# A change to a kernel

A Trainium2 kernel in raw Bass. Each change is traced through the code before it is run; then its result is given, and at the end why.

## The inputs

The reference program's inputs, by name, type and shape:

~~~text
x: float32 [1, 128, 512]
ctx_2048: float32 [1, 12544, 512]
L0_xattn_q_w: float32 [512, 512]
L0_xattn_q_b: float32 [512]
L0_xattn_k_w: float32 [512, 512]
L0_xattn_k_b: float32 [512]
L0_xattn_v_w: float32 [512, 512]
L0_xattn_v_b: float32 [512]
L0_xattn_k_img_w: float32 [512, 512]
L0_xattn_k_img_b: float32 [512]
L0_xattn_v_img_w: float32 [512, 512]
L0_xattn_v_img_b: float32 [512]
L0_xattn_o_w: float32 [512, 512]
L0_xattn_o_b: float32 [512]
L0_xattn_norm_q_w: float32 [512]
L0_xattn_norm_k_w: float32 [512]
L0_xattn_norm_k_img_w: float32 [512]
L0_attn_wq_codes: float32 [512, 2048]
L0_attn_wq_scales: float32 [16, 2048]
L0_attn_bq: float32 [2048]
L0_attn_wk_codes: float32 [512, 2048]
L0_attn_wk_scales: float32 [16, 2048]
L0_attn_bk: float32 [2048]
L0_attn_wv_codes: float32 [512, 2048]
L0_attn_wv_scales: float32 [16, 2048]
L0_attn_bv: float32 [2048]
L0_attn_wo_codes: float32 [2048, 512]
L0_attn_wo_scales: float32 [64, 512]
L0_attn_bo: float32 [512]
L0_ffn_gate_w: float32 [32, 512]
L0_ffn_gate_bias: float32 [32]
L0_ffn_w1: float32 [32, 512, 256]
L0_ffn_w2: float32 [32, 256, 512]
L0_ffn_w3: float32 [32, 512, 256]
L0_ffn_shared_gate: float32 [512, 512]
L0_ffn_shared_up: float32 [512, 512]
L0_ffn_shared_down: float32 [512, 512]
~~~

## The kernel

This version passes the check below. Parts that the changes do not touch are left out, as marked.

~~~python
import concourse.bass as bass
from concourse import mybir
from contextlib import ExitStack
F32 = mybir.dt.float32
F32R = mybir.dt.float32r
ALU = mybir.AluOpType
ACT = mybir.ActivationFunctionType
AX = mybir.AxisListType
P = 128
D = 512
DC = D // P
NH, HD = 16, 32
HC = P // HD
NK = 12544
IMG = 257
GK = 512
GT = GK // P
IT = 3
CD = DC // 2
NPOS = 7
TXT0 = IMG - 1
NG = 1 + (NK - TXT0) // GK
# ... lines 23 to 27 left out
QB = 32
# ... lines 29 to 38 left out
def program(nc, t, out):
    ctx = ExitStack()
    with ctx:
# ... lines 42 to 44 left out
        def sb(name, off, shape, dt=F32):
# ... lines 46 to 58 left out
        q_rows = sb("q_rows", 56 * KB, [P, 4, D])
# ... lines 60 to 77 left out
        kb = [sb(f"kb{i}", at * KB, [P, D]) for i, at in enumerate((168, 170, 60))]
        KB_OF = (0, 1, 2, 1)
        squares = sb("squares", 172 * KB, [P, D])
        NP = 4
        p_sb = [sb(f"p{i}", (176 + 2 * i) * KB, [P, GK]) for i in range(NP)]
        PT_AT = (184, 186, 188, 174, 198, 200, 202, 204)
        NPT = len(PT_AT)
        pt_sb = [sb(f"pt{i}", at * KB, [P, GK]) for i, at in enumerate(PT_AT)]
        k_bias = [sb(f"k_bias{i}", at * KB, [P, D]) for i, at in enumerate((200, 190))]
# ... lines 87 to 99 left out
        k_ss, k_r = small[:, c:c + GT], small[:, c + GT:c + 2 * GT]
# ... lines 101 to 104 left out
        zero_col, ln_eps, rms_eps, minus_half = (small[:, i:i + 1] for i in range(208, 212))
        one_col, rstd_neg = small[:, 221:222], small[:, 222:223]
        k_t, r_t = small[:, 212:212 + GT], small[:, 220:221]
        wo = sb("wo", 144 * KB, [P, DC, D])
        xnt = kb[1]
        TA = 3 * P
        ln_x, ln_xt, q_sq = pt_sb[0], pt_sb[1], sb("q_sq", 202 * KB, [P, D])
        q_thrice = [sb(f"q_thrice{i}", at * KB, [P, NH, NST * HD]) for i, at in enumerate((104, 184))]
        qf, qn = sb("q_biased", 192 * KB, [P, D]), sb("q_normed", 174 * KB, [P, D])
        p_tail = sb("p_tail", 176 * KB, [P, NP, GK])[:, :, IMG:]
        QKV = "qkv"
        NWT = SH
        NW = 4 * NWT
        W_STEP, W_FIRST = 3, 2
        codes = [sb(f"codes{i}", (96 + 2 * i) * KB, [P, D]) for i in range(2)]
        code_scale = sb("code_scale", 100 * KB, [P, D])
# ... lines 121 to 158 left out
        score, sc, gw = (rt[:, i, :] for i in range(3))
# ... lines 160 to 165 left out
        ps = [ctx.enter_context(nc.psum_tensor(f"ps{i}", [P, 512], F32)) for i in range(8)]
        ps_a, ps_t, ps_pt, ps_o = ps[0:2], ps[2], (ps[3], ps[7]), ps[4]
# ... lines 168 to 182 left out
        e_qh, e_qt, e_qst, e_qlo = semaphore("q_scaled"), semaphore("q_transposed"), semaphore("q_stacked"), semaphore("q_low_stacked")
# ... lines 184 to 189 left out
        e_sum, e_ahi, e_ab = semaphore("key_sums"), semaphore("block_hi"), semaphore("block_split")
# ... lines 191 to 194 left out
        e_kb, e_sq, e_r, e_kn = semaphore("k_biased"), semaphore("k_squared"), semaphore("k_rms"), semaphore("k_normed")
        e_kt, e_khi, e_klo, e_v = semaphore("k_transposed"), semaphore("kt_hi"), semaphore("kt_lo"), semaphore("v_stored")
        e_stk = [[semaphore(f"keys_stacked{i}_{j}") for j in range(HC)] for i in range(2)]
# ... lines 198 to 209 left out
        e_cl = [semaphore(f"codes_loaded{i}") for i in range(2)]
# ... lines 211 to 234 left out
        def rows_of(ap):
            return ap.partition_broadcast(P)
# ... lines 237 to 239 left out
        UNROLL = 6
        def steps(eng, step):
            for s in range(NG + 2):
                step(eng, s, s % UNROLL)
        W_SLOT = (6, 5, 2, 3, 4, 6)
        IMAGE_TILES = ((0, 1), (1, 1), (2, GT - IT + 1))
        def parts(s, loop):
            return (loop or 1 <= s < NG), (loop or s + 1 < NG), (loop or 1 <= s <= NG), (loop or s >= 2)
        NPROD = NPOS * 3 * CD
        SLOTS = NH // 2
# ... lines 250 to 256 stand in the diff
            return (*ps_s, *ps_a)[h % 4] if draining(s, h) else ps_s[h % NS]
        def behind(g, h, lag):
            return (g, h - lag) if h >= lag else (g - 1, h - lag + NH)
        def stored_by_dve(g, h):
            return h in (BY_DVE if g < NG - 2 else BY_DVE_LAST)
# ... lines 262 to 274 left out
        def tile_of(array, i):
            return array[i:i + 1] if isinstance(i, int) else array[bass.ds(i, 1)]
        @block.sync
        def _(eng):
            def load_weight(i):
                eng.dma_start(stage[i][:, :, :], wview(t[W_NAMES[i] + "_wt"])).then_inc(e_w[i], 16)
            def load(g, p):
                at = p * CD * P
                first = TXT0 + (g - 1) * GK + at if isinstance(g, int) else bass.ds(g * GK + (TXT0 - GK + at), CD * P)
                keys = slice(first, first + CD * P) if isinstance(g, int) else first
                eng.dma_start(cx[:, :, at:at + CD * P], cxt[:, :, keys]).then_inc(e_c[p], 16)
            def stack(p, image):
                keys = slice(0, IMG + 1 if image else GK)
                for j in range(HC):
                    for r, part in enumerate((kt_hi, kt_lo, kt_hi)):
                        eng.dma_start(stk[r * HD:(r + 1) * HD, p * NH // 2 + j:(p + 1) * NH // 2:HC, keys].bitcast(F32),
                                      part[j * HD:(j + 1) * HD, CD * p:CD * (p + 1), keys].bitcast(F32)).then_inc(e_stk[p][j], 16)
# ... lines 292 to 298 left out
            load(1, 0)
            load_weight(2)
            load_weight(3)
            load(1, 1)
            def pass_codes(s, k, m, loop):
                i = s * W_STEP + (k - W_FIRST * W_STEP)
                if not loop and not 0 <= i <= NW:
                    return
                b = (m + k) % 2
                if loop or i >= 1:
                    eng.wait_ge(e_cm, i)
                    eng.dma_start(tile_of(scaled, i - 1).rearrange("o p f -> p (o f)"), codes[1 - b][:, :]).then_inc(e_cs[1 - b], 16)
                if not loop and i == NW:
                    return
# ... lines 313 to 321 stand in the diff
                    if not loop and s == 1:
                        eng.wait_ge(e_wlo, 7)
                        eng.wait_ge(e_pp, NPOS)
                    else:
                        eng.wait_ge(e_qk, (s - 1) * NH)
                    stack(1, not loop and s == 1)
# ... lines 328 to 350 stand in the diff
                    for i, n in enumerate(["o_b", "v_b", "v_img_b"]):
                        eng.dma_start(o_rows[:, i, :], rows_of(t[n])).then_inc(e_orows, 16)
            steps(eng, step)
# ... lines 354 to 358 left out
            eng.wait_ge(e_pp, 2 * (NG - 1) * NPOS)
# ... lines 360 to 363 left out
            eng.wait_ge(e_kt, NG * GT)
            eng.wait_ge(e_v, NG * GT)
            eng.wait_ge(e_pv, (NG - 1) * (NH // HC))
            load_matrix("k")
            eng.wait_ge(e_qk, NG * NH)
            load_matrix("v")
            eng.wait_ge(e_pv, NG * (NH // HC))
# ... lines 371 to 394 left out
        def _(eng):
# ... lines 396 to 412 left out
            def rsqrt(dst, src, eps):
                eng.tensor_tensor(r_t, src, eps, ALU.add).then_inc(e_pool, 1)
# ... lines 415 to 418 left out
            def key_norm(s, j, n):
                eng.wait_ge(e_sq, s * GT + j + 1)
                eng.tensor_tensor(k_t[:, j:j + 1], k_ss[:, j:j + 1], rms_eps, ALU.add).then_inc(e_rt, n)
                eng.wait_ge(e_rt, s * GT + j + 1)
                eng.tensor_tensor(k_r[:, j:j + 1], k_t[:, j:j + 1], minus_half, ALU.pow).then_inc(e_r, n)
# ... lines 424 to 430 stand in the diff
            def image():
                eng.wait_ge(e_var, 1)
                rsqrt(rstd, mv[:, 1:2], ln_eps)
                eng.wait_ge(e_cx0, 16)
                for j, n in IMAGE_TILES:
# ... lines 436 to 438 left out
                    eng.tensor_tensor(img_c_hi[j][:, :, :], img_cx[:, :, part], ones.broadcast_to((P, DC, P)), ALU.mult).then_inc(e_chi, n)
                    eng.wait_ge(e_chi, j + 1)
                    eng.tensor_tensor(img_c_lo[j][:, :, :], img_cx[:, :, part], img_c_hi[j][:, :, :].bitcast(F32), ALU.subtract).then_inc(e_clo, n)
                keys = cx[:, :, 0:2 * P]
                eng.wait_ge(e_c[0], 16)
                eng.wait_ge(e_clo, GT)
                eng.tensor_tensor(pair_hi[:, :, :], keys, ones.broadcast_to((P, DC, 2 * P)), ALU.mult).then_inc(e_ahi, 1)
                eng.wait_ge(e_qsq, 1)
                eng.tensor_scalar(r_t, q_ss, RMS_EPS, float(HD), ALU.add, ALU.mult).then_inc(e_pool, 1)
                n_pool[0] += 1
                eng.wait_ge(e_pool, n_pool[0])
                eng.tensor_tensor(q_r, r_t, minus_half, ALU.pow).then_inc(e_rs, 1)
# ... lines 451 to 460 stand in the diff
                eng.wait_ge(e_wlo, 3)
                eng.wait_ge(e_tt, 2)
                eng.tensor_tensor(b21, b21, t2[:, :, :], ALU.subtract).then_inc(e_tt, 1)
            def image_part():
# ... lines 465 to 467 left out
                eng.tensor_tensor(o3, o3, rl.unsqueeze(2).broadcast_to((P, NH, HD)), ALU.mult).then_inc(e_img, 1)
                for i in (1, 2):
                    eng.wait_ge(e_img, i)
                    eng.tensor_tensor(o_st[0][:, :], o_st[0][:, :], o_rows[:, i, :], ALU.add).then_inc(e_img, 1)
# ... lines 472 to 474 left out
            def step(eng, s, m, loop=False):
                cur, nxt, _, _ = parts(s, loop)
# ... lines 477 to 482 left out
                def free(p, i):
                    if s > 0:
                        eng.wait_ge(e_pp, s * (2 * NPOS) + (NPOS * (p - 1) + i + 1))
                def first_sums(p):
                    eng.wait_ge(e_c[p], s * 16 + 16)
                    if loop or s or p:
                        eng.wait_ge(e_ab, s * (2 * NPOS) + (NPOS * p - 2))
                    eng.tensor_tensor(sum_x[:, :, :], quarter(p, 0, 1), quarter(p, 1, 1), ALU.add).then_inc(e_sum, 1)
                    eng.wait_ge(e_sum, s * 8 + (4 * p - 3))
                    if loop or s or p:
                        eng.wait_ge(e_ab, s * (2 * NPOS) + (NPOS * p - 1))
                    eng.tensor_tensor(sum_y[:, :, :], sum_x[:, :, :], quarter(p, 0, 0), ALU.subtract).then_inc(e_sum, 1)
                def third_sum(p):
                    eng.wait_ge(e_ab, s * (2 * NPOS) + (NPOS * p + 4))
# ... lines 497 to 499 left out
                def split_first(p):
# ... lines 501 to 503 left out
                    eng.tensor_tensor(hi, tile1, ones.unsqueeze(3).broadcast_to((P, 2, CD, P)), ALU.mult).then_inc(e_ahi, 1)
                    eng.wait_ge(e_ahi, s * 12 + (6 * p - 4))
                    eng.tensor_tensor(lo, tile1, hi.bitcast(F32), ALU.subtract).then_inc(e_ab, 2)
                def split(p, i, of, made):
# ... lines 508 to 510 left out
                    eng.tensor_tensor(block(i, 0), of, ones.broadcast_to((P, CD, P)), ALU.mult).then_inc(e_ahi, 1)
                    eng.wait_ge(e_ahi, s * 12 + (6 * p - 5 + i))
                    eng.tensor_tensor(block(i, 1), of, block(i, 0).bitcast(F32), ALU.subtract).then_inc(e_ab, 1)
                if s == 0:
                    image()
                strass = nxt and s > 0
                if strass:
# ... lines 518 to 524 stand in the diff
                    key_norm(s, 2, 1)
# ... lines 526 to 535 stand in the diff
                    first_sums(1)
                if cur:
# ... lines 538 to 543 stand in the diff
                        key_norm(s + 1, 0, 1)
                    if s == 0:
                        last_weight_sum()
                    split(1, 2, sum_y[:, :, :], 2)
                scale_codes(s * W_STEP - (W_FIRST * W_STEP - 1), (m + 1) % 2, loop)
                if nxt:
# ... lines 550 to 554 left out
                    if s == 0:
                        key_norm(1, 0, 1)
# ... lines 557 to 561 left out
                if s in (NG - 1, NG):
# ... lines 563 to 565 left out
                    eng.tensor_tensor(o3, o3, al.unsqueeze(2).broadcast_to((P, NH, HD)), ALU.mult).then_inc(e_osc, 1)
# ... lines 567 to 569 left out
            eng.tensor_tensor(x_again[:, :], x_again[:, :], o_rows[:, 0, :], ALU.add).then_inc(e_xb, 1)
# ... lines 571 to 583 left out
            eng.tensor_scalar(rstd_neg, rstd, -1.0, None, ALU.mult).then_inc(e_rs, 1)
        @block.scalar
        def _(eng):
            copy, exp, square = ACT.Copy, ACT.Exp, ACT.Square
            def split_weight(i):
                if i <= 2:
                    eng.wait_ge(e_w[i], 16)
                if i < 2:
                    eng.activation(img_hi[i][:, :, :], stage[i][:, :, :], copy).then_inc(e_whi, 1)
                elif i == 2:
                    eng.wait_ge(e_wlo, 2)
                    eng.activation(w_t[:, 0:2, 0, :], stage[2][:, :, :].rearrange("p (i c) o -> p i (c o)", i=2), copy).then_inc(e_whi, 1)
                else:
# ... lines 597 to 603 left out
                    if i == 8:
                        eng.wait_ge(e_pp, NPOS)
                    if i > 4:
                        eng.wait_ge(e_tt, (2, 1, 4, 3)[i - 5])
                    eng.activation(w_t[:, W_SLOT[i - 3], 0, :], (b12, b22, t2[:, :, :], t1[:, :, :], b12, b21)[i - 3].rearrange("p c o -> p (c o)"),
                                   copy).then_inc(e_whi, 1)
            def store_row(i):
                eng.wait_ge(e_row, i + 1)
                dst = k_bias[i // 5][:, :] if i in (1, 5) else q_rows[:, (i + 1) // 2 if i < 3 else i - 1, :]
                eng.activation(dst, ROW_BANKS[i][:, :], copy).then_inc(e_rowc, 1)
            eng.wait_ge(e_pool, 4)
            eng.activation(row_sel[:, :, :], row_ones[:, :, :], copy).then_inc(e_rowh, 1)
            eng.wait_ge(e_rowl, 16)
            eng.activation(row_hi[:, :], row_sb[:, :], copy).then_inc(e_rowh, 1)
# ... lines 618 to 620 left out
            eng.activation(ln_xt[:, :], ps_o[:, :], copy).then_inc(e_lnxc, 1)
# ... lines 622 to 624 left out
            def stack_queries(i, lo, hi):
                for c in range(lo, hi):
                    eng.wait_ge(e_qt, i * DC + c + 1)
                    eng.activation(q_st[i][0:NST * HD, c * HC:(c + 1) * HC, :],
                                   ps_q[c][0:NST * HD, :].rearrange("p (j q) -> p j q", j=HC), copy).then_inc(e_qst, 1)
            def square_keys(g, j, n):
                eng.wait_ge(e_kb, g * GT + j + 1)
                if g or j:
                    eng.wait_ge(e_sq, g * GT + j)
                eng.activation(squares[:, :], kb[KB_OF[j]][:, :], square, scale=D ** -0.5,
                               accum_out=k_ss[:, j:j + 1]).then_inc(e_sq, n)
            def scale_keys(g, j, n):
                eng.wait_ge(e_r, g * GT + j + 1)
                eng.activation(kb[KB_OF[j]][:, :], kb[KB_OF[j]][:, :], copy, scale=k_r[:, j:j + 1]).then_inc(e_kn, n)
            def keys_high(g, j, n):
                eng.wait_ge(e_kt, g * GT + j + 1)
                eng.activation(kt_hi[:, :, j * P:(j + 1) * P],
                               ps_t[:, :].rearrange("p (c k) -> p c k", c=DC), copy).then_inc(e_khi, n)
            def image():
                def values(j):
# ... lines 645 to 649 left out
                    eng.activation(v[:, :], ps_a[j % 2][:, :], copy).then_inc(e_v, IMAGE_TILES[j][1])
                split_weight(1)
                eng.wait_ge(e_qb, 1)
                eng.activation(q_sq[:, :], qf[:, :], square, scale=D ** -0.5, accum_out=q_ss).then_inc(e_qsq, 1)
                square_keys(0, *IMAGE_TILES[0])
# ... lines 655 to 662 stand in the diff
                scale_keys(0, *IMAGE_TILES[2])
                keys_high(0, *IMAGE_TILES[1])
                values(0)
                stack_queries(0, 0, DC)
                eng.wait_ge(e_qh, 2)
                eng.activation(q_thrice[1][:, :, :].rearrange("p h (r d) -> p h r d", r=NST),
                               qf[:, :].rearrange("p (h d) -> p h d", h=NH).unsqueeze(2).broadcast_to((P, NH, NST, HD)),
                               copy).then_inc(e_q3, 1)
                keys_high(0, *IMAGE_TILES[2])
# ... lines 672 to 679 left out
            def plain_values(j):
                eng.wait_ge(*((e_pp, NPOS) if j else (e_vp, GT + 1)))
                eng.activation(v_first[1][j][:, :], ps_a[0][:, :], copy).then_inc(e_v, 1)
            def step(eng, s, m, loop=False):
                cur, nxt, score, end = parts(s, loop)
# ... lines 685 to 697 left out
                def store(h, lag):
                    gp, hp = behind(g, h, lag)
                    if not stored_by_dve(gp, hp) and (score if gp == g else end):
                        eng.wait_ge(e_pt, gp * NH + hp + 1)
                        if gp > 0 or hp >= NPT:
                            eng.wait_ge(e_pv, gp * (NH // HC) + (hp - NPT) // HC + 1)
                        n = P * (IT if gp == 0 else GT)
                        eng.activation(pt_sb[hp % NPT][:, 0:n], ps_pt[hp % 2][:, 0:n], copy).then_inc(e_pta, 1)
                def store_product(p, i):
                    dst, done = ((u2_sb, e_u2), (p5_sb, e_p5))[i - 2]
                    eng.wait_ge(e_pp, s * (2 * NPOS) + (NPOS * p + i + 1))
                    if loop or s > 0:
                        eng.wait_ge(e_v, s * GT + (2 * p + GT))
                    eng.activation(dst[:, :], ps_a[(p + i + 1) % 2][:, :], copy).then_inc(done, 1)
                def exponential(h):
# ... lines 713 to 716 left out
                    if not loop and s == 2:
                        eng.activation(pb[:, 0:1], zero_col, copy).then_inc(e_mask, 1)
# ... lines 719 to 723 left out
                def store_attention():
                    eng.wait_ge(e_pv, (s - 2) * (NH // HC) + NH // HC - (1 if s > NG else 0))
                    if s > 2:
                        eng.wait_ge(e_ot, s - 2)
                    if s <= NG:
                        eng.activation(ot_sb[:, :], ps_o[:, :], copy).then_inc(e_oc, 1)
                    else:
                        eng.activation(ot_sb[:, 0:TA], ps_o[:, 0:TA], copy).then_inc(e_oc, 1)
                        eng.wait_ge(e_pv, NG * (NH // HC))
                        eng.activation(ot_sb[:, TA:], ps_s[0][:, 0:P], copy).then_inc(e_oc, 1)
                def slot(j):
                    p, kk = j // (SLOTS // 2) - 1, j % (SLOTS // 2)
                    more = nxt if p == 0 else cur
                    if more and kk == 2:
                        store_product(p, 2)
                    if cur and j == 1:
                        square_keys(s, SQUARE_AT[j], 1)
# ... lines 741 to 747 stand in the diff
                        square_keys(s, SQUARE_AT[j], 1)
                    if cur and j in KT_AT:
                        if j == KT_AT[0]:
                            stacked_last()
                        keys_high(s, KT_AT.index(j), 1)
                    if score:
# ... lines 754 to 756 left out
                    if score:
                        exponential(2 * j + 1)
                    if cur and j in SCALE_AT:
# ... lines 760 to 762 left out
                def drain(h):
                    if cur and h == 8:
                        keys_high(s, 2, 1)
                        square_keys(s, 3, 1)
                    if end and s >= NG and h == 7:
                        store_attention()
                    if score:
# ... lines 770 to 777 stand in the diff
                        store(h, 2)
                for j in range(SLOTS):
                    if draining(s, 2 * j):
# ... lines 781 to 784 left out
                if score:
# ... lines 786 to 790 left out
            def self_high(i):
# ... lines 792 to 797 left out
                eng.activation(weight_hi[i % NWH][:, :, :], self_block(weight, i), copy).then_inc(e_shi, 1)
            self_high(0)
            eng.wait_ge(e_at, 1)
            eng.activation(xnt[:, 0:TA], ps_t[:, 0:TA], copy).then_inc(e_atc, 1)
            eng.wait_ge(e_at, 2)
            eng.activation(xnt[:, TA:], ps_s[0][:, 0:P], copy).then_inc(e_atc, 1)
# ... lines 804 to 806 left out
            eng.activation(ynt_hi[:, :], ps_t[:, :], copy).then_inc(e_lntc, 1)
            def store_heads(i, b):
                eng.wait_ge(e_tr, NB * i + b + 1)
                eng.activation((sqt, skt)[i][:, b * 512:(b + 1) * 512], ps_tr[b % 2][:, :], copy).then_inc(e_trc, 1)
# ... lines 811 to 820 left out
            for b in range(NB):
                eng.wait_ge(e_smax, b + 1)
                for i in range(HB):
                    h = b * HB + i
                    eng.activation(sp[:, h * P:(h + 1) * P], ps_sc[b][:, i * P:(i + 1) * P], exp,
                                               bias=s_nb[:, h:h + 1], scale=SD ** -0.5, accum_out=s_sum[:, h:h + 1]).then_inc(e_sexp, 1)
            for b in range(NB):
                eng.wait_ge(e_spt, b + 1)
                eng.activation(spt[:, b * 512:(b + 1) * 512], ps_tr[b % 2][:, :], copy).then_inc(e_sptc, 1)
                if b:
                    eng.wait_ge(e_so, b)
                    eng.activation(sot[:, (b - 1) * 512:b * 512], ps_sc[b - 1][:, :], copy).then_inc(e_soc, 1)
            eng.wait_ge(e_so, NB)
            eng.activation(sot[:, (NB - 1) * 512:], ps_sc[NB - 1][:, :], copy).then_inc(e_soc, 1)
# ... lines 835 to 846 left out
            eng.activation(x3t[:, :], ps_t[:, :], copy).then_inc(e_lntc, 1)
            eng.activation(x3t_hi[:, :], ps_t[:, :], copy).then_inc(e_x3hi, 1)
            eng.wait_ge(e_lg, 1)
            eng.wait_ge(e_rs, 5)
            eng.activation(score, ps_lg[:, 0:NE], exp, scale=rstd_neg).then_inc(e_lge, 1)
            for n in range(NX):
# ... lines 853 to 855 left out
                eng.activation(m_a[n % 2][:, :], ps_h[n % 2][:, 0:NF], ACT.Silu, scale=rstd).then_inc(e_act, 1)
# ... lines 857 to 860 left out
                eng.activation(m_hi[n % 2][:, :], ps_ht[n % 2][:, 0:NF], copy).then_inc(e_mhi, 1)
        @block.vector
        def _(eng):
# ... lines 864 to 891 left out
            eng.tensor_scalar(ln_x[:, :], x_sb[:, :], mv[:, 0:1], rstd, ALU.subtract, ALU.mult).then_inc(e_lnx, 1)
# ... lines 893 to 895 left out
            def queries_low(i, lo, hi):
                low = slice((NST - 1) * HD, NST * HD)
                for c in range(lo, hi):
                    heads = q_st[i][low, c * HC:(c + 1) * HC, :]
                    eng.wait_ge(e_qst, i * DC + c + 1)
                    eng.tensor_tensor(heads, ps_q[c][low, :].rearrange("p (j q) -> p j q", j=HC), heads.bitcast(F32),
                                      ALU.subtract).then_inc(e_qlo, 1)
            def keys_low(g, j, n):
                part = slice(j * P, (j + 1) * P)
                eng.wait_ge(e_khi, g * GT + j + 1)
                eng.tensor_tensor(kt_lo[:, :, part], ps_t[:, :].rearrange("p (c k) -> p c k", c=DC),
                                  kt_hi[:, :, part].bitcast(F32), ALU.subtract).then_inc(e_klo, n)
            def image():
                def keys(j):
                    eng.wait_ge(e_kp, j + 1)
                    eng.tensor_tensor(kb[j][:, :], ps_a[j % 2][:, :], k_bias[0][:, :], ALU.add).then_inc(e_kb, IMAGE_TILES[j][1])
                eng.wait_ge(e_rowc, 1)
                eng.wait_ge(e_qp, 1)
                eng.tensor_tensor(qf[:, :], ps_s[0][:, :], q_rows[:, 0, :], ALU.add).then_inc(e_qb, 1)
                eng.wait_ge(e_rowc, 2)
                keys(0)
                split_weight(1)
                eng.wait_ge(e_rowc, NROW)
# ... lines 919 to 932 stand in the diff
                split_weight(4)
                queries_low(1, 0, 2)
                plain_keys(0)
# ... lines 936 to 940 left out
            def plain_keys(j):
                eng.wait_ge(e_kp, GT + j + 1)
                eng.wait_ge(e_kt, j * GT)
                eng.tensor_tensor(kb[KB_OF[j]][:, :], ps_a[1][:, :], k_bias[1][:, :], ALU.add).then_inc(e_kb, 1)
            def by_head(o):
                return o[:, :].rearrange("p (h d) -> p h d", h=NH)
            def step(eng, s, m, loop=False):
                cur, nxt, score, end = parts(s, loop)
# ... lines 949 to 955 left out
                def done(s, p, i):
                    eng.wait_ge(e_pp, s * (2 * NPOS) + (NPOS * p + i + 1))
                def bank(p, i):
                    return ps_a[(p + i + 1) % 2][:, :]
                def first_key_tile_started(p):
                    j = 2 if p < 0 else 0
                    done(s, p, 0)
                    eng.wait_ge(e_kt, s * GT + (j + 1 - GT if p < 0 else 1))
                    eng.tensor_tensor(kb[KB_OF[j]][:, :], bank(p, 0), k_bias[1][:, :], ALU.add).then_inc(e_kpre, 1)
                def first_key_tile(p):
# ... lines 966 to 968 left out
                    eng.tensor_tensor(kb[KB_OF[j]][:, :], bank(p, 1), kb[KB_OF[j]][:, :], ALU.add).then_inc(e_kb, 1)
                def second_key_tile(s, p):
                    j = 3 if p == -1 else 1
                    done(s, p, 6)
                    eng.wait_ge(e_kt, s * GT + (2 if j == 3 else GT))
                    eng.tensor_tensor(kb[KB_OF[j]][:, :], bank(p, 6), k_bias[1][:, :], ALU.add).then_inc(e_kb, 1)
                def values(p, k):
                    v = v_second[par][k] if p < 0 else v_first[(m + 1) % 3][k]
                    done(s, p, 4 if k else 5)
                    if k:
                        eng.wait_ge(e_p5, s * 2 + p)
                        if loop or s >= 2:
                            eng.wait_ge(e_pv, (s - 1) * (NH // HC))
                    else:
                        eng.wait_ge(e_u2, s * 2 + p)
                    eng.tensor_tensor(v[:, :], bank(p, 4 if k else 5), (p5_sb if k else u2_sb)[:, :], ALU.add).then_inc(e_v, 1)
                def store(h, lag):
                    gp, hp = behind(g, h, lag)
                    if stored_by_dve(gp, hp) and (score if gp == g else end):
                        eng.wait_ge(e_pt, gp * NH + hp + 1)
                        if gp > 0 or hp >= NPT:
                            eng.wait_ge(e_pv, gp * (NH // HC) + (hp - NPT) // HC + 1)
                        n = P * (IT if gp == 0 else GT)
                        eng.tensor_copy(pt_sb[hp % NPT][:, 0:n], ps_pt[hp % 2][:, 0:n]).then_inc(e_pte, 1)
# ... lines 993 to 1003 left out
                def scale_attention():
# ... lines 1005 to 1008 left out
                    eng.tensor_tensor(l_st[st], l_st[st], al, ALU.mult).then_inc(e_l1, 1)
                    eng.wait_ge(e_exp, (s - 2) * NH + NH)
                    eng.wait_ge(e_l1, (s - 2) + 1)
                    eng.tensor_tensor(l_st[st], l_st[st], ls[par], ALU.add).then_inc(e_l2, 1)
                    o3 = by_head(o_st[st])
                    if not loop and s == NG + 1:
                        eng.wait_ge(e_img, 3)
                        eng.wait_ge(e_l2, NG)
# ... lines 1017 to 1019 left out
                        eng.tensor_tensor(o_st[1][:, :], o_st[1][:, :], o_st[0][:, :], ALU.add).then_inc(e_osc, 1)
                    elif s < NG - 1:
                        eng.tensor_tensor(o3, o3, al.unsqueeze(2).broadcast_to((P, NH, HD)), ALU.mult).then_inc(e_osc, 1)
                def add_attention():
                    eng.wait_ge(e_ot, (s - 2) + 1)
                    eng.wait_ge(e_osc, (s - 2) + 1)
                    if not loop and s == NG + 1:
                        for i, (src, part) in enumerate(((ps_t[:, 0:TA], slice(0, TA)), (ps_s[1][:, 0:P], slice(TA, D)))):
# ... lines 1028 to 1030 left out
                            eng.wait_ge(e_ot, NG + i)
                            chain(eng.tensor_tensor(dst.rearrange("p (h d) -> p h d", h=n), src.rearrange("p (h d) -> p h d", h=n),
                                                    heads, ALU.mult))
                            eng.tensor_tensor(dst, dst, o_st[1][:, part], ALU.add).then_inc(e_osum, 1)
                    else:
                        eng.tensor_tensor(o_st[st][:, :], ps_t[:, :], o_st[st][:, :], ALU.add).then_inc(e_oadd, 1)
                def slot(j):
                    p, kk = j // (SLOTS // 2) - 1, j % (SLOTS // 2)
                    more = nxt if p == 0 else cur
                    if cur and j == 0 and s > 1:
                        second_key_tile(s - 1, 0)
                    if cur and j == 4:
                        second_key_tile(s, -1)
                    if s == 1 and j == 1:
                        eng.wait_ge(e_wlo, 9)
                    if more and kk == 1:
                        first_key_tile(p)
# ... lines 1048 to 1057 stand in the diff
                        first_key_tile_started(p)
                    if more and kk == 3:
                        values(p, 0)
                    if s == 1 and j == 0:
                        split_weight(8)
                    if end and j == 5:
                        scale_attention()
                    if end and j == OT_AT:
                        add_attention()
                def drain(h):
                    if cur and h == 8:
                        second_key_tile(s, -1)
                        keys_low(s, 2, 1)
                    if score:
# ... lines 1072 to 1096 left out
            eng.tensor_tensor(x1[:, :], ps_a[0][:, :], x_again[:, :], ALU.add).then_inc(e_x1, 1)
            eng.wait_ge(e_x1, 1)
            center(yn[:, :], x1[:, :])
            def add_bias(n, b):
# ... lines 1101 to 1104 left out
                eng.scalar_tensor_tensor(part, ps_pj[b % 2][:, :], rstd, part, ALU.mult, ALU.add).then_inc(e_pjb, 1)
            eng.wait_ge(e_lntc, 1)
            eng.tensor_tensor(ynt_lo[:, :], ps_t[:, :], ynt_hi[:, :].bitcast(F32), ALU.subtract).then_inc(e_ylo, 1)
# ... lines 1108 to 1177 left out
            for n in range(NX):
# ... lines 1179 to 1182 left out
                eng.scalar_tensor_tensor(m_h[n % 2][:, :], ps_h[n % 2][:, NF:2 * NF], g, m_a[n % 2][:, :],
                                         ALU.mult, ALU.mult).then_inc(e_hid, 1)
# ... lines 1185 to 1193 left out
            eng.tensor_tensor(y_out[:, :], ps_y[:, :], x2[:, :], ALU.add).then_inc(e_fin, 1)
        @block.tensor
        def _(eng):
            def transposes(dst, src, n=DC):
                for c in range(n):
                    last = eng.transpose(dst[:, c * P:(c + 1) * P], src[:, c * P:(c + 1) * P], ident[:, :])
                return last
# ... lines 1201 to 1223 left out
            def transpose_queries(i):
                eng.wait_ge(e_q3 if i else e_qh, 1)
# ... lines 1226 to 1231 left out
            def image():
                def product(i, j):
# ... lines 1234 to 1238 left out
                    elif u >= 2:
                        eng.wait_ge(e_kb, u - 1)
                    halves = [(img_c_hi[j][:, k, :], img_c_lo[j][:, k, :]) for k in range(DC)]
                    w = [(img_hi[i][:, k, :], img_lo[i][:, k, :]) for k in range(DC)]
                    split_product(ps_a[u % 2][:, :], halves, w, 0, 3 * DC).then_inc((e_kp, e_vp)[i], IMAGE_TILES[j][1])
                def transpose_keys(j):
                    eng.wait_ge(e_kn, j + 1)
                    if j:
                        eng.wait_ge(e_klo, j)
                    transposes(ps_t, kb[j]).then_inc(e_kt, IMAGE_TILES[j][1])
                eng.wait_ge(e_wlo, 1)
                for j in range(IT):
                    if j < 2:
                        eng.wait_ge(e_rowc, j + 1)
                    product(0, j)
                eng.wait_ge(e_rowc, NROW)
# ... lines 1255 to 1263 left out
                eng.wait_ge(e_ab, NPOS)
                for j in range(2):
                    keys = slice(j * P, (j + 1) * P)
                    a = [(pair_hi[:, c, keys], pair_lo[:, c, keys]) for c in range(DC)]
                    for of, at in (("k", (0, 1)), ("v", (6, 5))):
                        eng.wait_ge(e_wlo, 3 if of == "k" else 5)
                        if of == "k":
                            eng.wait_ge(*((e_kb, GT + 1) if j else (e_v, 2)))
# ... lines 1272 to 1278 left out
                last.then_inc(e_pp, NPOS)
            FRESH = (0, 1, 3)
            def step(eng, s, m, loop=False):
                cur, nxt, score, end = parts(s, loop)
# ... lines 1283 to 1288 left out
                def begin(p, i):
                    before = s * GT + (2 * p + GT)
                    eng.wait_ge(e_ab, s * (2 * NPOS) + (NPOS * p + i + 1))
# ... lines 1292 to 1295 left out
                    elif i == 1:
                        eng.wait_ge(e_kb, before)
                    elif i == 2:
                        eng.wait_ge(e_kpre, s * 2 + p)
                    elif i == 3:
                        eng.wait_ge(e_kb, before + 1)
# ... lines 1302 to 1318 left out
                def transpose_keys(j):
                    eng.wait_ge(e_kn, s * GT + j + 1)
# ... lines 1321 to 1323 left out
                    transposes(ps_t, kb[KB_OF[j]]).then_inc(e_kt, 1)
                def products_of_queries(h):
                    if h % (NH // 2) < HC:
                        eng.wait_ge(e_stk[h // (NH // 2)][h % HC], s * (16 * NST))
                    if not loop and s == 1 and h == 0:
                        eng.wait_ge(e_qlo, 2 * DC)
                    if s == NG - 1 and h in (10, 11):
                        eng.wait_ge(e_kb if h == 10 else e_v, NG * GT)
                    elif draining(s, h) and (s, h) not in ((NG - 1, 8), (NG - 1, 9)):
# ... lines 1333 to 1338 left out
                def transpose_probabilities(h, lag):
                    gp, hp = behind(g, h, lag)
                    if score if gp == g else end:
                        eng.wait_ge(e_exp, gp * NH + hp + 1)
                        if gp > 0 or hp >= 2:
                            go, ho = behind(gp, hp, 2)
                            dve = stored_by_dve(go, ho)
                            eng.wait_ge(e_pte if dve else e_pta, stored(dve, go, ho))
                        transposes(ps_pt[hp % 2], p_sb[hp % NP], IT if gp == 0 else GT).then_inc(e_pt, 1)
                def weigh_values(gp, hp):
                    for dve, e in ((True, e_pte), (False, e_pta)):
                        eng.wait_ge(e, stored(dve, gp, hp))
                    if hp == HC - 1:
                        eng.wait_ge(e_v, gp * GT + GT)
                        if gp > 0:
                            eng.wait_ge(e_oc, gp)
                    c = hp // HC
                    back = s - gp
                    vb = v_first[(m - back) % 3] + v_second[(m - back) % 2]
                    nk = IT if gp == 0 else GT
                    into = ps_s[0][:, 0:P] if s == NG + 1 and c == TA // P else ps_o[:, c * P:(c + 1) * P]
                    if s == NG + 1 and c == TA // P:
                        eng.wait_ge(e_oc, NG)
                        transposes(ps_t, ot_sb, TA // P).then_inc(e_ot, 1)
                    for k in range(nk):
                        for jp in range(HC):
                            head = c * HC + jp
                            last = eng.matmul(into[jp * HD:(jp + 1) * HD, :],
                                              vb[k][:, head * HD:(head + 1) * HD],
                                              pt_sb[head % NPT][:, k * P:(k + 1) * P],
                                              start=(k == 0), stop=(k == nk - 1))
                    last.then_inc(e_pv, 1)
                def transpose_attention():
                    eng.wait_ge(e_oc, (s - 2) + 1)
                    if cur:
                        eng.wait_ge(e_klo, s * GT + GT)
# ... lines 1375 to 1387 stand in the diff
                        transpose_attention()
# ... lines 1389 to 1394 stand in the diff
                    if cur and h == 8:
# ... lines 1396 to 1403 stand in the diff
                    if hp % HC == HC - 1 and (score if gp == g else end):
                        weigh_values(gp, hp)
                    if end and h == 12 and s <= NG:
                        transpose_attention()
                    if end and h == 12 and s == NG + 1:
                        eng.wait_ge(e_oc, NG + 1)
# ... lines 1410 to 1418 left out
            transposes(ps_t, o_st[0], TA // P).then_inc(e_at, 1)
# ... lines 1420 to 1427 left out
            transposes(ps_t, yn).then_inc(e_lnt, 1)
# ... lines 1429 to 1462 left out
            def weigh_values(b):
                eng.wait_ge(e_sptc, b + 1)
                eng.wait_ge(e_pjb, 2 * NB + b + 1)
                for h in range(b * HB, (b + 1) * HB):
                    part = slice(h * P, (h + 1) * P)
                    last = eng.matmul(ps_sc[b][:, (h % HB) * P:(h % HB + 1) * P], sv[:, part], spt[:, part], start=True, stop=True)
                last.then_inc(e_so, 1)
# ... lines 1470 to 1550 left out
def kernel(**inputs):
    import numpy as np
# ... lines 1553 to 1555 left out
    def lay(a):
        return np.ascontiguousarray(np.asarray(a))
    arrays = {"x": lay(inputs["x"][0]), "ctx_t": lay(np.asarray(inputs["ctx_2048"])[0].T)}
    arrays["first_rows"] = lay(np.concatenate([np.asarray(inputs["L0_xattn_" + n]) for n in FIRST_ROWS]).reshape(len(FIRST_ROWS), -1))
    for n in NAMES:
        arrays[n] = lay(inputs["L0_xattn_" + n])
    for n in ["q", "k", "v", "k_img", "v_img", "o"]:
        arrays[n + "_wt"] = lay(np.asarray(inputs[f"L0_xattn_{n}_w"]).T)
    tiles, scales = [], []
# ... lines 1565 to 1571 stand in the diff
    gate, up, down = (np.asarray(inputs["L0_ffn_shared_" + n]) for n in ("gate", "up", "down"))
    halves = [slice(i * NF, (i + 1) * NF) for i in range(NSH)]
    w1 = np.concatenate([np.stack([gate[:, h] for h in halves]), np.asarray(inputs["L0_ffn_w1"])])
    w3 = np.concatenate([np.stack([up[:, h] for h in halves]), np.asarray(inputs["L0_ffn_w3"])])
    w2 = np.concatenate([np.stack([down[h, :] for h in halves]), np.asarray(inputs["L0_ffn_w2"])])
    rows = np.concatenate([np.concatenate([w1, w3], axis=2), w2], axis=1)
    arrays["experts"] = lay(rows.reshape(NX, 3, 2, P, D).transpose(0, 1, 3, 2, 4).reshape(NX, 3, P, 2 * D))
    arrays["gate_wt"] = lay(np.asarray(inputs["L0_ffn_gate_w"]).T)
    nc = bacc.Bacc("TRN2", target_bir_lowering=False, num_devices=1)
    t = {n: nc.dram_tensor(n, a.shape, mb.dt.from_np(a.dtype), kind="ExternalInput").ap() for n, a in arrays.items()}
# ... lines 1582 to 1584 left out
    return r.results[0]["out"].reshape(1, P, D)
~~~

## The check

Each version is built for the chip and then run in the instruction-level simulator with its race detector on. The run must end, and the outputs must be finite and agree with the reference within bounds. A version can fail by a data race, a semaphore race, a deadlock, NaN or inf, wrong values, a read of memory that it has not written, or a refusal by the build. The simulator fills memory that was never written with NaN and refuses most reads of bytes that still belong to an earlier tile.

## Change 1, to the kernel above

~~~diff
--- before.py
+++ after.py
@@ -250,7 +250,8 @@
         PROD = (0, 12, 18, 30, NPROD)
         PV_AT, KT_AT, OT_AT = (1, 5), (2, 3, 4, 5), 6
         SQUARE_AT, SCALE_AT = {0: 1, 1: 2, 4: 3}, {1: 1, 2: 2, 4: 3}
-        BY_DVE, BY_DVE_LAST = (2, 3, 10, 11), (0, 1, 7, 8, 10, 15)
+        BY_DVE, BY_DVE_LAST = (0, 2, 8, 10), (0, 1, 7, 8, 10, 15)
+        LAG = 3
         def draining(s, h):
             return s >= NG or (s == NG - 1 and h >= NH // 2)
         def score_bank(s, h):
@@ -313,9 +314,11 @@
                 if loop or i >= 2:
                     eng.wait_ge(e_cs[b], i * 8 - 8 * b)
                 eng.dma_start(codes[b][:, :], tile_of(t["codes"], i).rearrange("o p f -> p (o f)")).then_inc(e_cl[b], 16)
-                for r in range(P // QB):
-                    eng.dma_start(code_scale[r * QB:(r + 1) * QB, :],
-                                  tile_of(t["code_scales"], i)[:, r, :].partition_broadcast(QB)).then_inc(e_cl[b], 16)
+                eng.dma_start(code_scale[:, :], tile_of(t["code_scales"], i).rearrange("o p f -> p (o f)")).then_inc(e_cl[b], 16)
+            def load_next(s):
+                if s + 2 < NG:
+                    eng.wait_ge(e_ab, s * (2 * NPOS) + NPOS)
+                    load(s + 2, 0)
             def step(eng, s, m, loop=False):
                 cur, nxt, score, _ = parts(s, loop)
                 if score:
@@ -328,23 +331,23 @@
                 if nxt and (loop or s > 0):
                     eng.wait_ge(e_ab, s * (2 * NPOS))
                     load(s + 1, 1)
+                if s > 0:
+                    pass_codes(s - 1, 2, (s - 1) % UNROLL, loop)
                 pass_codes(s, 0, m, loop)
-                if loop or s + 2 < NG:
-                    eng.wait_ge(e_ab, s * (2 * NPOS) + NPOS)
-                    load(s + 2, 0)
                 if s == 0:
+                    load_next(s)
                     eng.wait_ge(e_klo, GT)
                     eng.wait_ge(e_vp, GT)
                     stack(0, True)
                 pass_codes(s, 1, m, loop)
                 if 1 <= s < NG:
+                    load_next(s)
                     eng.wait_ge(e_klo, s * GT + GT)
                     if score:
                         eng.wait_ge(e_qk, s * NH - NH // 2)
                     stack(0, False)
                     if not loop and s == NG - 1:
                         eng.dma_start(x_again[:, :], t["x"]).then_inc(e_xa, 16)
-                pass_codes(s, 2, m, loop)
                 if not loop and s == NG - 2:
                     for b in range(2):
                         eng.wait_ge(e_cs[b], 16 * (NW // 2))
@@ -424,7 +427,7 @@
             def scale_codes(i, b, loop):
                 if not loop and not 0 <= i < NW:
                     return
-                n = 16 * (1 + P // QB)
+                n = 16 * 2
                 eng.wait_ge(e_cl[b], i * (n // 2) + (n - b * n // 2))
                 eng.tensor_tensor(codes[b][:, :], codes[b][:, :], code_scale[:, :], ALU.mult).then_inc(e_cm, 1)
             ones = one_col.unsqueeze(2)
@@ -451,10 +454,10 @@
                 key_norm(0, 0, 1)
                 eng.wait_ge(e_ahi, 1)
                 eng.tensor_tensor(pair_lo[:, :, :], keys, pair_hi[:, :, :].bitcast(F32), ALU.subtract).then_inc(e_ab, NPOS)
+                key_norm(0, 1, 1)
                 eng.wait_ge(e_w[2], 16)
                 eng.wait_ge(e_w[3], 16)
                 eng.tensor_tensor(t1[:, :, :], b12, b11, ALU.subtract).then_inc(e_tt, 1)
-                key_norm(0, 1, 1)
                 key_norm(0, 2, IMAGE_TILES[2][1])
                 eng.wait_ge(e_tt, 1)
                 eng.tensor_tensor(t2[:, :, :], b22, t1[:, :, :], ALU.subtract).then_inc(e_tt, 1)
@@ -518,7 +521,6 @@
                     first_sums(0)
                 if cur:
                     key_norm(s, 1, 1)
-                scale_codes(s * W_STEP - (W_FIRST * W_STEP + 1), (m + 1) % 2, loop)
                 if strass:
                     split_first(0)
                 if cur:
@@ -526,10 +528,11 @@
                 if strass:
                     split(0, 2, sum_y[:, :, :], 2)
                     split(0, 3, sum_x[:, :, :], 0)
+                scale_codes(s * W_STEP - (W_FIRST * W_STEP + 1), (m + 1) % 2, loop)
+                if strass:
                     third_sum(0)
                     split(0, 4, sum_x[:, :, :], 3)
                     fourth_sum(0)
-                scale_codes(s * W_STEP - W_FIRST * W_STEP, m % 2, loop)
                 if strass:
                     split(0, 5, sum_y[:, :, :], 4)
                 if nxt:
@@ -538,6 +541,7 @@
                     key_norm(s, 3, 1)
                 if strass:
                     split(0, 6, quarter(0, 1, 1), 0)
+                scale_codes(s * W_STEP - W_FIRST * W_STEP, m % 2, loop)
                 if nxt:
                     split_first(1)
                     if s > 0:
@@ -655,8 +659,8 @@
                 for i in range(3, NROW):
                     store_row(i)
                 scale_keys(0, *IMAGE_TILES[0])
+                square_keys(0, *IMAGE_TILES[1])
                 split_weight(2)
-                square_keys(0, *IMAGE_TILES[1])
                 keys_high(0, *IMAGE_TILES[0])
                 square_keys(0, *IMAGE_TILES[2])
                 scale_keys(0, *IMAGE_TILES[1])
@@ -741,7 +745,7 @@
                     if nxt and j == 5:
                         square_keys(s + 1, 0, 1)
                     for h in (2 * j, 2 * j + 1):
-                        store(h, 2)
+                        store(h, LAG)
                     if end and j == 2:
                         store_attention()
                     if cur and j in (0, 4):
@@ -770,8 +774,8 @@
                         exponential(h)
                     if cur and h == 8:
                         scale_keys(s, 3, 1)
-                    if cur and h == 9:
-                        store(h, 3)
+                    if cur and h in (8, 9):
+                        store(h, LAG)
                     if cur and h == 10:
                         keys_high(s, 3, 1)
                     if s >= NG or h > 9:
@@ -919,14 +923,14 @@
                 eng.wait_ge(e_rs, 2)
                 chain(eng.scalar_tensor_tensor(qn[:, :], qf[:, :], q_r, q_rows[:, 1, :], ALU.mult, ALU.mult))
                 keys(1)
+                keys(2)
                 eng.tensor_tensor(q_thrice[0][:, :, :].rearrange("p h (r d) -> p h r d", r=NST), by_stack(qn[:, :]),
                                   by_stack(q_rows[:, 2, :]), ALU.mult).then_inc(e_qh, 1)
                 eng.wait_ge(e_qh, 1)
-                keys(2)
                 keys_low(0, *IMAGE_TILES[0])
+                eng.tensor_tensor(qf[:, :], qn[:, :], q_rows[:, 3, :], ALU.mult).then_inc(e_qh, 1)
                 split_weight(2)
                 keys_low(0, *IMAGE_TILES[1])
-                eng.tensor_tensor(qf[:, :], qn[:, :], q_rows[:, 3, :], ALU.mult).then_inc(e_qh, 1)
                 queries_low(0, 0, DC)
                 keys_low(0, *IMAGE_TILES[2])
                 split_weight(3)
@@ -1048,10 +1052,14 @@
                     if more and kk == 3:
                         values(p, 1)
                     for h in (2 * j, 2 * j + 1):
-                        store(h, 2)
+                        if j not in PV_AT:
+                            store(h, LAG)
                     if score:
                         maximum(2 * j)
                         maximum(2 * j + 1)
+                    for h in (2 * j, 2 * j + 1):
+                        if j in PV_AT:
+                            store(h, LAG)
                     if cur and j in KT_AT:
                         keys_low(s, KT_AT.index(j), 1)
                     if more and kk == 0:
@@ -1375,13 +1383,10 @@
                     transposes(ps_t, ot_sb).then_inc(e_ot, 1)
                 def slot(j):
                     p, kk = j // (SLOTS // 2) - 1, j % (SLOTS // 2)
-                    if j in PV_AT and (score if j == PV_AT[1] else end):
-                        for c in range(NH // HC // 2):
-                            weigh_values(*behind(g, 2 * j, 7 - HC * c))
                     if s == 1 and j == 1:
                         eng.wait_ge(e_pz, 1)
                     for h in (2 * j, 2 * j + 1):
-                        transpose_probabilities(h, 2)
+                        transpose_probabilities(h, LAG)
                     if cur and j in KT_AT:
                         transpose_keys(KT_AT.index(j))
                     if end and j == OT_AT:
@@ -1389,6 +1394,9 @@
                     if score:
                         products_of_queries(2 * j)
                         products_of_queries(2 * j + 1)
+                    if j in PV_AT and (score if j == PV_AT[1] else end):
+                        for c in range(NH // HC // 2):
+                            weigh_values(*behind(g, 2 * j, 7 - HC * c))
                     if nxt if p == 0 else cur:
                         products_of_pair(p, kk)
                 def drain(h):
@@ -1396,8 +1404,7 @@
                         transpose_keys(2)
                     if score:
                         products_of_queries(h)
-                    if (s, h) != (NG - 1, 8):
-                        transpose_probabilities(h, 3)
+                    transpose_probabilities(h, LAG)
                     if cur and h == 10:
                         transpose_keys(3)
                     gp, hp = behind(g, h, 6)
@@ -1565,7 +1572,7 @@
     for n in "qkvo":
         c, f = np.asarray(inputs[f"L0_attn_w{n}_codes"]), np.asarray(inputs[f"L0_attn_w{n}_scales"])
         tiles.append(c.reshape(c.shape[0] // P, P, c.shape[1] // D, D).transpose(0, 2, 1, 3).reshape(-1, P, D))
-        scales.append(f.reshape(c.shape[0] // P, P // QB, c.shape[1] // D, D).transpose(0, 2, 1, 3).reshape(-1, P // QB, D))
+        scales.append(np.repeat(f, QB, axis=0).reshape(c.shape[0] // P, P, c.shape[1] // D, D).transpose(0, 2, 1, 3).reshape(-1, P, D))
         arrays["b" + n] = lay(inputs["L0_attn_b" + n])
     arrays["codes"], arrays["code_scales"] = lay(np.concatenate(tiles)), lay(np.concatenate(scales))
     arrays["gate_bias"] = lay(inputs["L0_ffn_gate_bias"])
~~~

### Trace

1. Hunks in order.
   - Constants: `BY_DVE` becomes (0, 2, 8, 10); `LAG = 3` is new.
   - Sync: `code_scale` comes by one DMA instead of four (`e_cl`). `load(s + 2, 0)` moves into `load_next`, after `pass_codes(s, 1)`. `pass_codes(s, 2)` moves to the head of the next step.
   - Pool: `n = 16 * 2` in `scale_codes`; `key_norm(0, 1, 1)` comes before the `e_w` waits; two `scale_codes` calls come later.
   - Scalar: `square_keys(0, 1)` precedes `split_weight(2)`; stores use `LAG`; drain stores at h = 8 and 9.
   - Vector image part: `keys(2)` moves above the `q_thrice[0]` product, and the `qf` product moves up. It touches `kb[2]`, `q_rows`, `qf`.
   - Vector slot: stores use `LAG`, after `maximum` when j is 1 or 5.
   - Tensor: `weigh_values` moves after the transposes and scores; lag 3 everywhere; the (NG - 1, 8) exception goes.
   - Host: scales are repeated to 128 rows.

2. Codes and scales. `np.repeat(f, QB, axis=0)` gives one row per code row, and the reshape matches that of `codes`, so a tile is [128, 512], as `code_scale` is. Each tile adds 16 + 16 to `e_cl[b]`. For i = 2, b = 0 the wait is 2*16 + 32 = 64, two tiles; for i = 3, b = 1 it is 48 + 16 = 64, two tiles. `code_scale` has one buffer, and `eng.wait_ge(e_cm, i)` holds load i until product i - 1 is done. This closes.

3. Does delaying k = 2 make a cycle? NG = 1 + 12288/512 = 25. Step s of sync now passes i = 3s - 7, 3s - 6, 3s - 5, and Pool scales the same three in step s. Pass 3s - 7 waits for product 3s - 8, made in Pool's step s - 1. Pass 3s - 6 waits for the product after `split(0, 3, ...)`, and pass 3s - 5 for the one after `split(0, 6, ...)`. At s = 2 the first is i = -1 and returns. `load_next` waits for `e_ab` at 14s + 7, whose data Pool first needs in step s + 1. The printed lines show no cycle. NW depends on `SH`, whose definition is left out.

4. Lag 3 at the start of a slot, middle step. Tensor slot 1 transposes head 15 of the previous group and head 0 of this one, scores heads 2 and 3, then weighs 11 and 15. The weighing of 15 needs scalar's `store(2, LAG)`, which is head 15, placed before that engine's exponentials. Vector stores head 0 and waits for `e_pv` at 4*gp - 1, the weighing of head 11. Its `maximum` calls need only scores that precede the weighing on the tensor queue. The move keeps this free of a cycle.

5. Slot 5: heads 7 and 8 are transposed, then scores 10 and 11, then weighing of 3 and 7. Head 7 is stored by scalar; head 8 by vector after `e_pv` reaches 4*gp + 1, the weighing of 3. `ps_pt` reuse holds: head 7 needs the store of 5 and head 8 that of 6, both in slot 4. `p_sb` has 4 slots; exponential 2j + 1 needs transpose 2j - 3, which slot j issues before its scores. It closes.

6. Change to draining at s = 24, g = 23. Slot 3 stores heads 3 and 4; drain 8 and 9 store 5 and 6; drain 10 takes `store(h, 2)`, head 8. Is head 7 lost? For g = 23 `BY_DVE_LAST` holds 7 and 8, so scalar has neither to store. Drain 11 is head 9, and so on. Tensor goes 4 in slot 3, then 5 in drain 8, so removing the exception matches. Vector's drain lines are left out.

7. Scalar's `square_keys(0, 1)` and Pool's `key_norm(0, 1, 1)` earlier: the square waits for `e_kb` at 2 from vector's `keys(1)`, which follows `e_rs` at 2; Pool's `q_r` is issued before `key_norm(0, 0, 1)`. No cycle. This closes.

8. Vector image part: which bytes does `keys(2)` write? `eng.tensor_tensor(kb[j][:, :], ps_a[j % 2][:, :], ...)` with j = 2 writes `kb[2]`. The list is `enumerate((168, 170, 60))`, so `kb[2]` lies at 60 KB, and [P, 512] float32 is 2 KB per partition: 60 to 62 KB. `q_rows` is `sb("q_rows", 56 * KB, [P, 4, D])`, 8 KB: 56 to 64. Row 0 is 56, row 1 is 58, row 2 is 60 to 62, row 3 is 62. So `kb[2]` and `q_rows[:, 2, :]` are the same bytes.

9. Are those bytes dead by then? `store_row(3)` fills `q_rows[:, 2, :]` ((i = 3) gives index i - 1 = 2), and vector's `eng.wait_ge(e_rowc, NROW)` awaits it. Its reader is the `q_thrice[0]` product: `by_stack(q_rows[:, 2, :]), ALU.mult`. Before the change that product came first, `eng.wait_ge(e_qh, 1)` waited for it, and only then did `keys(2)` write. Now `keys(2)` comes directly before the product, and the wait on `e_qh` follows both.

10. Is the write ordered with the read? `keys(2)` waits for `e_kp` at 3, which tensor reaches by `product(0, 2)` without needing the queries, so it does run. It increments `e_kb`; vector waits for nothing between it and the product. The two are consecutive vector instructions, write then read of 60 to 62 KB. The Trainium skill's VectorE page says the drain between such instructions does not make a same-engine read after write safe; a semaphore is needed. Elsewhere this code puts such a wait in, for example `eng.wait_ge(e_l1, (s - 2) + 1)`. Here there is none: an unordered pair. Were it ordered, the product would multiply by key values in place of the stored row, and the scores would be wrong.

11. The `qf` product moved up reads `q_rows[:, 3, :]`, 62 to 64 KB, outside `kb[2]`. It overwrites `qf` after scalar's `q_sq` has read it, since vector awaited `e_rs` at 2, which Pool raises after `e_qsq`. No second fault there.

12. Weighing. The lag and code-load changes hold on the printed lines. The move of `keys(2)` destroys `q_rows[:, 2, :]` before its only printed read, on every schedule. It is met first as an unordered write and read of the same SBUF bytes in the image part, while the simulator runs; wrong values would appear only in the final comparison. The forecast is a data race, with wrong values as the second possibility.

Verdict before the run: it fails with a data race (chance of passing: 4 in 100).

### Result

The version failed with a data race.

~~~text
RaceCondition: Single-core race (core 0)
READ(q_rows_61) without proper synchronization with prior op WRITE(kb2_99) which is DVE instruction #11, but this READ is only synchronized with DVE instructions through #9.
Prior Instruction I-7646 : DVE TensorTensor out=[dt.float32@kb2_99_set:[[512, 128], [1, 512]]] in=[dt.float32@ps0_set:[[512, 128], [1, 512]], dt.float32@k_bias0_113_set:[[512, 128], [1, 512]]] op=AluOpType.add  update:S[k_biased]+=2
Current Instruction I-7647 : DVE TensorTensor out=[dt.float32@q_thrice0_125_set:[[1536, 128], [1, 1536]]] in=[dt.float32@q_normed_128_set:[[512, 128], [32, 16], [0, 3], [1, 32]], dt.float32@q_rows_61_set+1024:[[2048, 128], [32, 16], [0, 3], [1, 32]]] op=AluOpType.mult  update:S[q_scaled]++1
~~~

## Trying a fix

Steps 8 to 10 found this fault: DVE instruction #11 is `keys(2)` writing kb2_99 (`k_biased` += 2), and the `q_thrice[0]` product reads q_rows_61 at element 1024, row 2, synchronized only through #9. Both hold 60 to 62 KB; the product must read first and be awaited.

~~~diff
--- before.py
+++ after.py
@@ -924,8 +924,8 @@
                 chain(eng.scalar_tensor_tensor(qn[:, :], qf[:, :], q_r, q_rows[:, 1, :], ALU.mult, ALU.mult))
                 keys(1)
-                keys(2)
                 eng.tensor_tensor(q_thrice[0][:, :, :].rearrange("p h (r d) -> p h r d", r=NST), by_stack(qn[:, :]),
                                   by_stack(q_rows[:, 2, :]), ALU.mult).then_inc(e_qh, 1)
                 eng.wait_ge(e_qh, 1)
+                keys(2)
                 keys_low(0, *IMAGE_TILES[0])
                 eng.tensor_tensor(qf[:, :], qn[:, :], q_rows[:, 3, :], ALU.mult).then_inc(e_qh, 1)
~~~

The product reads row 2 first, and the existing wait for `e_qh` at 1 orders `keys(2)` after that read, so the pair closes. The early `qf` product stays and uses row 3. No count or space changes. A second fault may still hide behind the first, most likely in the lag of 3 around the drain, where vector's lines are left out, or in the later code loads. The printed counts there agree, so a pass is likely. Chance of passing: 85 in 100.

The patched version passed the check.

The run confirms the cause: with the read first, the check passes. The patch cures the fault; the patched version was not run on a chip. It gives up the early `keys(2)`, the one hunk line taken back, and keeps the early `qf` product. Another place to mend would be the placement of image tile 2, off 60 to 62 KB; whether room is free elsewhere rests on left-out lines. The other hunks passed together; none was tested alone.

## Why change 1 failed

The deciding rule is that queue order alone does not make it safe for a vector instruction to read bytes that the preceding vector instruction wrote; a wait that covers that write, or an explicit drain, must stand between them. Here a wait alone would not have been enough, because the row had to be read before it was overwritten. It comes from the race message and from the Trainium skill's VectorE page, which reports stale reads there. Before the change the product came first and `eng.wait_ge(e_qh, 1)` stood before `keys(2)`, so the row was dead when it was overwritten.

A chip would be harmed. Completed in order, the write leaves key values where the row should be; a stale read could only spare some of the row. The failing version was not run on a chip.

The trace in hindsight. Steps 8 to 10 decided it and hold. Step 10 says "Were it ordered, the product would multiply by key values"; that is right, since the row is gone by then. Step 1 misplaces two moves, without effect on the verdict: the moved `pass_codes(s - 1, 2, ...)` comes after `load(s + 1, 1)`, not at the head of the step, and at s = 0 `load_next` stands before `pass_codes(s, 1)`. Step 3 leaned on the left-out definition of `SH`, and step 6 on vector's left-out drain lines. The patched version keeps the lag, the code loads and the moved weighing, so its pass settles those doubts in the simulator only.

To carry over. When a write into a buffer placed by hand moves ahead of other instructions, compute its byte range, find every name that covers those bytes, and check that the last reads of the old contents still come before the write and are ordered with it.
